# Transformer block with attention, shared expert and routed experts in float32

A Trainium2 kernel in raw Bass, and a series of changes to it. Each change is traced through the code, then its result is given.

`sequences` runs turns 0 to 17 over 16 sequences. Turn `i` projects sequence `i`, runs attention for sequence `i - 1`, and finishes sequence `i - 2` with the output projection, second norm, router and shared expert. Turns 2 to 15 run in a `Fori` loop two at a time, with `par` choosing between the two `xres` buffers. PE fills two dense PSUM banks that scalar and vector drain, gpsimd normalises and scatters routing records into `slots`, and sync loads `xin` and `xres` and stores `x2n` and `out`. Counting semaphores with thresholds computed from the turn number order all of this. `experts` then gathers rows of `x2n` by slot, applies each expert's weights and adds the results into `out`.

## The inputs

The reference program's inputs, by name, type and shape:

~~~text
L0_attn_x: float32 [16, 512, 512]
L0_attn_Wqkv: float32 [512, 1536]
L0_attn_bqkv: float32 [1536]
L0_attn_Wo: float32 [512, 512]
L0_attn_bo: float32 [512]
L0_ffn_router_w: float32 [32, 512]
L0_ffn_e_bias: float32 [32]
L0_ffn_W_gate: float32 [32, 512, 256]
L0_ffn_W_up: float32 [32, 512, 256]
L0_ffn_W_down: float32 [32, 256, 512]
L0_ffn_shared_gate: float32 [512, 512]
L0_ffn_shared_up: float32 [512, 512]
L0_ffn_shared_down: float32 [512, 512]
~~~

## The kernel

This version passes the check below. Parts that the changes do not touch are left out, as marked.

~~~python
from contextlib import ExitStack
import numpy as np
import concourse.bass as bass
from concourse import mybir
F32 = mybir.dt.float32
I32 = mybir.dt.int32
ALU = mybir.AluOpType
ACT = mybir.ActivationFunctionType
AX = mybir.AxisListType
P = 128
BATCH, SEQ, D = 16, 512, 512
TOKENS = BATCH * SEQ
TT = SEQ // P
DK = D // P
HEADS, HD = 16, 32
GH = P // HD
HG = HEADS // GH
STEPS = HG * TT
SCALE = float(HD) ** -0.5
MASKED = -10000.0 / SCALE
EPS = 1e-5
I2 = 512
IB = I2 // P
E, TOPK, NG, TOPG = 32, 4, 8, 3
GE = E // NG
ROUTE_SCALE = 2.5
CAP = (5 * TOKENS // 4 + E - 1) // E
CS = -(-CAP // P)
CAPP = CS * P
LASTC = CAP - (CS - 1) * P
SLOTS = E * CAPP
IE = 256
JB = IE // P
LOW, HIGH = -3.0e38, 3.0e38
GROUPS = ([("out", t, 4) for t in range(TT)] + [("xT", t, 1) for t in range(TT)]
# ... lines 36 to 39 left out
PROJ = ("xT", "q", "k", "v")
N_PROJ = sum(k in PROJ for k, _, _ in GROUPS)
N_TAIL = len(GROUPS) - N_PROJ
SLOTS_STEP = 8
def schedule(proj, tail):
    out, counts, at = [], {True: 0, False: 0}, 0
    for kind, n, pieces in GROUPS:
# ... lines 47 to 50 left out
        at += pieces
    assert at <= STEPS * SLOTS_STEP and len(out) % 2 == 0
    return out
def setup(nc, a, c, ps):
    with ExitStack() as ctx:
        sem = lambda n: ctx.enter_context(nc.semaphore(n))
# ... lines 57 to 71 left out
        def _(sp):
            for w, name in enumerate(("shared_gate", "shared_up", "shared_down")):
                sp.dma_start(raw[w][:, :, :], a[name].rearrange("(i p) d -> p i d", p=P)).then_inc(loaded[w], 16)
            sp.dma_start(rw_raw, a["router_w"]).then_inc(loaded[3], 16)
            sp.dma_start(bqk_raw, a["bqkv"][0:2 * D].rearrange("(f p) -> f p", p=P)).then_inc(loaded[4], 16)
            direct = [
                (c["wqkv"][:, :, :], a["Wqkv"].rearrange("(k p) n -> p k n", p=P)),
                (c["wo"][:, :, :], a["Wo"].rearrange("(k p) n -> p k n", p=P)),
                (c["bv"][:, :], a["bqkv"][2 * D:3 * D].rearrange("(o n) -> o n", o=1).broadcast_to([P, D])),
                (c["bo"][:, :], a["bo"].rearrange("(o n) -> o n", o=1).broadcast_to([P, D])),
                (c["ebias"][:, :], a["e_bias"].rearrange("(o n) -> o n", o=1).broadcast_to([P, E])),
            ]
            for to, of in direct:
                sp.dma_start(to, of).then_inc(direct_loaded, 16)
            sp.wait_ge(direct_loaded, 16 * len(direct))
            sp.wait_ge(filled, 2)
            sp.dma_start(a["slots"].rearrange("(e s) w -> e (s w)", e=E),
                         c["S"][0:E, 0:2, :].rearrange("e a n -> e (a n)")[:, 0:2 * CAPP]).then_inc(tables_written, 16)
            for name in ("x2n", "out"):
                for n in range(CS):
                    sp.dma_start(a[name][TOKENS + n * P:TOKENS + (n + 1) * P, :], c["S"][:, 2, :]).then_inc(tables_written, 16)
            sp.wait_ge(tables_written, 16 * (1 + 2 * CS))
        @block.gpsimd
        def _(pool):
            z = pool.memset(c["ident"][:, :], 0.0)
            pool.memset(c["maskrow"][:, :], 0.0)
            pool.memset(c["before"][:, :], 1.0)
            pool.memset(c["ones"][:, :], 1.0)
            pool.memset(c["half"][:, :], -0.5)
            pool.memset(c["carry"][:, :], 0.0)
            pool.memset(c["gval"][:, :, :], LOW)
            pool.memset(c["grep"][:, :, :], LOW)
            pool.memset(c["mval"][:, :, :], LOW)
            pool.memset(c["erep"][:, :, :], LOW)
            pool.memset(c["S"][:, :, :], 0.0).then_inc(zeroed, 1)
            pool.wait_ge(zeroed, 1)
            pool.affine_select(out=c["ident"][:, :], in_=c["ident"][:, :], compare_op=ALU.not_equal, fill=1.0,
                               base=0, pattern=[[-1, P]], channel_multiplier=1)
            tri = c["maskrow"][:, SEQ - P:SEQ]
            pool.affine_select(out=tri, in_=tri, compare_op=ALU.is_ge, fill=MASKED,
                               base=0, pattern=[[-1, P]], channel_multiplier=1)
            pool.affine_select(out=c["before"][:, :], in_=c["before"][:, :], compare_op=ALU.is_gt, fill=0.0,
                               base=0, pattern=[[1, P]], channel_multiplier=-1)
            pool.iota(c["tok_i"][:, :], pattern=[[P, TT]], base=0, channel_multiplier=1)
            pool.iota(c["eoff_i"][:, :, :], pattern=[[0, TT], [CAPP, E]], base=1, channel_multiplier=0)
            pool.iota(c["fill_i"], pattern=[[P, CS], [1, P]], base=TOKENS, channel_multiplier=0).then_inc(made, 1)
        @block.vector
        def _(dve):
            dve.wait_ge(made, 1)
            dve.tensor_copy(c["tok"][:, :], c["tok_i"][:, :])
            dve.tensor_copy(c["eoff"][:, :, :], c["eoff_i"][:, :, :]).then_inc(filled, 1)
            empty = c["S"][0:E, 0:2, :].rearrange("e a n -> e (a n)")[:, 0:2 * CAPP].rearrange("e (s w) -> e s w", w=2)
            dve.tensor_copy(empty[:, :, 0], c["fill_i"].rearrange("e c p -> e (c p)")).then_inc(filled, 1)
            for n, (w, k) in enumerate(jobs):
                dve.wait_ge(tr_done, n + 1)
                if w < 3:
                    dve.tensor_copy(dst[w][:, k, :], ps["dense"][n % 2][:, :]).then_inc(bank_free[n % 2], 1)
                elif w == 4:
                    dve.tensor_copy(c["bqk"][:, :], ps["dense"][n % 2][:, 0:2 * HG]).then_inc(bank_free[n % 2], 1)
                else:
                    dve.tensor_copy(c["rwT"][:, :, :], ps["dense"][n % 2][:, 0:DK * E].rearrange("p (k e) -> p k e", k=DK)
                                    ).then_inc(bank_free[n % 2], 1)
        @block.tensor
        def _(pe):
            pe.wait_ge(made, 1)
            for n, (w, k) in enumerate(jobs):
                if k == 0:
                    pe.wait_ge(loaded[w], 16)
                if n >= 2:
                    pe.wait_ge(bank_free[n % 2], n // 2)
                bank = ps["dense"][n % 2]
                for i in range(4 if w < 4 else 1):
                    if w == 4:
                        last = pe.transpose(bank[:, 0:2 * HG], bqk_raw, c["ident"][0:2 * HG, 0:2 * HG])
                    elif w < 3:
                        last = pe.transpose(bank[:, i * P:(i + 1) * P], raw[w][:, i, k * P:(k + 1) * P], c["ident"][:, :])
                    else:
                        last = pe.transpose(bank[:, i * E:(i + 1) * E], rw_raw[:, i * P:(i + 1) * P], c["ident"][0:E, 0:E])
                last.then_inc(tr_done, 1)
def sequences(nc, a, c, ps):
    with ExitStack() as ctx:
        sem = lambda n: ctx.enter_context(nc.semaphore(n))
        xin_loaded, xres_loaded = sem("xin_loaded"), sem("xres_loaded")
        x2n_stored, out_stored = sem("x2n_stored"), sem("out_stored")
        slots_scattered = sem("slots_scattered")
        proj_done, tail_done = sem("proj_done"), sem("tail_done")
        x1_ready, gate_used, pos_used = sem("x1_ready"), sem("gate_used"), sem("pos_used")
# ... lines 159 to 165 left out
        rstd1_ready, rstd2_ready = sem("rstd1_ready"), sem("rstd2_ready")
        xres_biased, out_ready = sem("xres_biased"), sem("out_ready")
        sig_exp, sel_ready, dest_ready = sem("sig_exp"), sem("sel_ready"), sem("dest_ready")
        dve_chain, settled = sem("dve_chain"), sem("settled")
        block = ctx.enter_context(nc.Block())
        x_v = a["x"].rearrange("b (t p) d -> b p t d", p=P)
        x2n_v = a["x2n"][0:TOKENS, :].rearrange("(b t p) d -> b p t d", b=BATCH, p=P)
        out_v = a["out"][0:TOKENS, :].rearrange("(b t p) d -> b p t d", b=BATCH, p=P)
        def turns(eng, turn):
            turn(0, 0, True, False, False)
            turn(1, 1, True, True, False)
            with eng.Fori(0, (BATCH - 2) // 2) as pair:
                turn(pair * 2 + 2, 0, True, True, True)
                turn(pair * 2 + 3, 1, True, True, True)
            turn(BATCH, 0, False, True, True)
            turn(BATCH + 1, 1, False, False, True)
        def settle(eng):
            eng.sem_inc(settled, 1)
        def done_wait(eng, i, kind, at):
            if kind in PROJ:
                eng.wait_ge(proj_done, i * N_PROJ + at + 1)
            else:
                eng.wait_ge(tail_done, (i - 2) * N_TAIL + at + 1)
        def read_wait(eng, i, kind, m):
            b = i - 2
            if kind == "out":
                eng.wait_ge(x1_ready, b * TT + m + 1)
            elif kind == "xT":
                eng.wait_ge(xT_ready, i * TT + m + 1)
            elif kind in ("q", "k"):
                eng.wait_ge(qk_ready, i * 2 * HG + 2 * m + (kind == "k") + 1)
            elif kind == "v":
                eng.wait_ge(v_ready, i * TT + m + 1)
            elif kind == "x2T":
                eng.wait_ge(x2T_ready, b * TT + m + 1)
            elif kind == "router":
                eng.wait_ge(sig_exp, b + 1)
            elif kind == "gate":
                eng.wait_ge(gate_used, b * IB + m + 1)
            elif kind == "up":
                eng.wait_ge(h_ready, b * IB + m + 1)
            elif kind == "pos":
                eng.wait_ge(pos_used, b + 1)
            elif kind == "down":
                eng.wait_ge(out_ready, (b + 1) * TT + m + 1)
        @block.sync
        def _(sp):
            def turn(i, par, proj, attn, fin):
                b = i - 2
                if proj:
                    if not (isinstance(i, int) and i == 0):
                        sp.wait_ge(proj_done, (i - 1) * N_PROJ + TT)
                    sp.dma_start(c["xin"][:, :, :], x_v[i]).then_inc(xin_loaded, 16)
                if attn:
                    if fin:
                        sp.wait_ge(xres_biased, (i - 1) * TT)
                        settle(sp)
                    sp.dma_start(c["xres"][1 - par][:, :, :], x_v[i - 1]).then_inc(xres_loaded, 16)
                if fin:
                    sp.wait_ge(ln2_normed, (b + 1) * TT)
                    sp.dma_start(x2n_v[b], c["x2n"][:, :, :]).then_inc(x2n_stored, 16)
                    sp.wait_ge(out_ready, (b + 2) * TT)
                    sp.dma_start(out_v[b], c["xres"][par][:, :, :]).then_inc(out_stored, 16)
                    sp.wait_ge(out_stored, (b + 1) * 16)
                    settle(sp)
            turns(sp, turn)
            sp.wait_ge(x2n_stored, 16 * BATCH)
            sp.wait_ge(out_stored, 16 * BATCH)
        @block.tensor
        def _(pe):
            ident = c["ident"][:, :]
            def dense(i, par, slot, groups, fin):
                hit = [g for g in groups if g[2] <= slot < g[2] + g[3]]
                if not hit:
                    return
                kind, m, first, pieces, pos, at = hit[0]
                k, b = slot - first, i - 2
                bank = ps["dense"][pos % 2]
                if k == 0 and pos >= 2:
                    read_wait(pe, i, *groups[pos - 2][0:2])
                elif k == 0 and not (isinstance(i, int) and i == 0):
                    pe.wait_ge(v_ready, min(i, BATCH) * TT if isinstance(i, int) else i * TT)
                    if fin:
                        pe.wait_ge(out_ready, (b + 1) * TT)
                blk = slice(m * P, (m + 1) * P)
                if kind == "out":
                    if k == 0:
                        pe.wait_ge(o_used, b * STEPS + STEPS - TT + m + 1)
                    last = pe.matmul(bank[:, :], c["aT"][par][:, k, blk], c["wo"][:, k, :], start=k == 0, stop=k == DK - 1)
                elif kind == "xT":
                    pe.wait_ge(ln1_normed, i * TT + m + 1)
                    for j in range(DK):
                        last = pe.transpose(bank[:, j * P:(j + 1) * P], c["xin"][:, m, j * P:(j + 1) * P], ident)
                elif kind in ("q", "k"):
                    if k == 0 and kind == "q" and m == 0:
                        pe.wait_ge(xT_ready, (i + 1) * TT)
                    off = (kind == "k") * D + m * P
                    last = pe.matmul(bank[:, :], c["wqkv"][:, k, off:off + P], c["xT"][:, k, :], start=k == 0, stop=k == DK - 1)
                elif kind == "v":
                    last = pe.matmul(bank[:, :], c["xT"][:, k, blk], c["wqkv"][:, k, 2 * D:3 * D], start=k == 0, stop=k == DK - 1)
                elif kind == "x2T":
                    pe.wait_ge(ln2_normed, b * TT + m + 1)
                    for j in range(DK):
                        last = pe.transpose(bank[:, j * P:(j + 1) * P], c["x2n"][:, m, j * P:(j + 1) * P], ident)
                elif kind == "router":
                    if k == 0:
                        pe.wait_ge(x2T_ready, (b + 1) * TT)
                    for j in range(DK):
                        last = pe.matmul(bank[:, k * E:(k + 1) * E], c["xT"][:, j, k * P:(k + 1) * P], c["rwT"][:, j, :],
                                         start=j == 0, stop=j == DK - 1)
                elif kind in ("gate", "up"):
                    w = c["sgT"] if kind == "gate" else c["suT"]
                    last = pe.matmul(bank[:, :], w[:, k, blk], c["xT"][:, k, :], start=k == 0, stop=k == DK - 1)
                elif kind == "pos":
                    pe.wait_ge(sel_ready, b + 1)
                    sel = c["sel"][:, :, :].rearrange("p t e -> p (t e)")
                    n = TT * E
                    pe.matmul(bank[:, 0:n], c["ones"][:, :], c["carry4"][:, :, :].rearrange("p t e -> p (t e)"), start=True, stop=False)
                    pe.matmul(bank[:, 0:n], c["before"][:, :], sel, start=False, stop=False)
                    for s in range(1, TT):
                        last = pe.matmul(bank[:, s * E:n], c["ones"][:, :], sel[:, 0:n - s * E], start=False, stop=s == TT - 1)
                elif kind == "down":
                    if m == 0:
# ... lines 289 to 292 left out
            def scores(i, par, s):
                hg, qt = divmod(s, TT)
                g = (i - 1) * STEPS + s
                if s == 0:
                    pe.wait_ge(qk_ready, i * 2 * HG)
                if not (isinstance(i, int) and i == 1 and s == 0):
                    pe.wait_ge(masked_done, g * GH)
                for h in range(GH):
# ... lines 301 to 304 left out
            def transpose_probs(i, s, h):
                g = (i - 1) * STEPS + s
                pe.wait_ge(exp_done, g * GH + h + 1)
                if not (isinstance(i, int) and i == 1 and s == 0 and h == 0):
                    pe.wait_ge(pT_copied, g * GH + h)
                for kt in range(s % TT + 1):
                    last = pe.transpose(ps["pT"][:, kt * P:(kt + 1) * P], c["S"][:, h, kt * P:(kt + 1) * P], ident)
                last.then_inc(pT_done, 1)
            def values(i, par, s):
# ... lines 314 to 317 left out
                pe.wait_ge(pT_copied, (g + 1) * GH)
                if not (isinstance(i, int) and i == 1 and s == 0):
                    pe.wait_ge(o_used, g)
                for kt in range(qt + 1):
# ... lines 322 to 327 left out
            def turn(i, par, proj, attn, fin):
                groups = schedule(proj, fin)
                for s in range(STEPS):
                    slot = s * SLOTS_STEP
                    if attn:
                        scores(i, 1 - par, s)
                    dense(i, par, slot, groups, fin)
                    if s == 0 and fin:
                        values(i - 1, par, STEPS - 1)
                    if s > 0 and attn:
                        values(i, 1 - par, s - 1)
                    dense(i, par, slot + 1, groups, fin)
                    dense(i, par, slot + 2, groups, fin)
                    for h in range(GH):
                        if attn:
                            transpose_probs(i, s, h)
                        dense(i, par, slot + 3 + h, groups, fin)
                    dense(i, par, slot + 7, groups, fin)
            turns(pe, turn)
        @block.scalar
        def _(act):
            def copies(i, par, slot, groups):
                hit = [g for g in groups if g[2] + g[3] - 1 == slot]
                if not hit:
                    return
                kind, m, _, _, pos, at = hit[0]
# ... lines 354 to 376 left out
            def copy_probs(i, s, h):
                g = (i - 1) * STEPS + s
                n = (s % TT + 1) * P
                act.wait_ge(pT_done, g * GH + h + 1)
                act.activation(c["pT"][:, h, 0:n], ps["pT"][:, 0:n], ACT.Copy).then_inc(pT_copied, 1)
            def turn(i, par, proj, attn, fin):
                groups = schedule(proj, fin)
                for s in range(STEPS):
                    slot = s * SLOTS_STEP
                    if attn:
                        exp(i, s, 0)
                        exp(i, s, 1)
                    copies(i, par, slot, groups)
                    if attn:
                        exp(i, s, 2)
                        exp(i, s, 3)
                    copies(i, par, slot + 1, groups)
                    copies(i, par, slot + 2, groups)
                    if attn:
                        copy_probs(i, s, 0)
                    copies(i, par, slot + 3, groups)
                    copies(i, par, slot + 4, groups)
                    if attn:
                        copy_probs(i, s, 2)
                    for n in (5, 6, 7):
                        copies(i, par, slot + n, groups)
            turns(act, turn)
        @block.vector
        def _(dve):
            chain = {"turn": 0, "links": 0}
            def link(ins):
                chain["links"] += 1
                ins.then_inc(dve_chain, 1)
                dve.wait_ge(dve_chain, chain["turn"] + chain["links"])
            def statistics(x, stats, mv):
                link(dve.bn_stats(stats, x))
                settle(dve)
                return dve.bn_aggr(mv, stats)
            def route(i):
# ... lines 416 to 429 left out
                link(dve.tensor_tensor(c["gval"][:, :, 0:NG], group(m1), group(m2), ALU.add))
                settle(dve)
                for t in range(TT):
                    last = dve.max(c["top8"][:, t, :], c["gval"][:, t, 0:NG])
                link(last)
                link(dve.tensor_copy(c["grep"][:, :, 0:TOPG], c["top8"][:, :, 0:TOPG]))
                settle(dve)
                for t in range(TT):
                    last = dve.match_replace(c["gout"][:, t, :], c["grep"][:, t, :], c["gval"][:, t, :], HIGH)
                link(last)
                link(dve.tensor_scalar(c["gmask"][:, :, :], c["gout"][:, :, 0:NG], HIGH / 2, None, ALU.is_ge))
                for t in range(TT):
                    last = dve.tensor_tensor(c["mval"][:, t, 0:E].rearrange("p (g e) -> p g e", e=GE),
                                             c["sc"][:, t, :].rearrange("p (g e) -> p g e", e=GE),
                                             c["gmask"][:, t, :].unsqueeze(2).broadcast_to([P, NG, GE]), ALU.mult)
                link(last)
                link(dve.tensor_scalar_add(c["mval"][:, :, 0:E], c["mval"][:, :, 0:E], 0.0))
                settle(dve)
                for t in range(TT):
                    last = dve.max(c["top8"][:, t, :], c["mval"][:, t, 0:E])
                link(last)
                link(dve.tensor_copy(c["erep"][:, :, 0:TOPK], c["top8"][:, :, 0:TOPK]))
                settle(dve)
                for t in range(TT):
                    last = dve.match_replace(c["eout"][:, t, :], c["erep"][:, t, :], c["mval"][:, t, :], HIGH)
                link(last)
                link(dve.tensor_scalar(c["sel"][:, :, :], c["eout"][:, :, 0:E], HIGH / 2, None, ALU.is_ge))
                dve.tensor_copy(c["carry4"][:, :, :], c["carry"][:, :].unsqueeze(1).broadcast_to([P, TT, E])).then_inc(sel_ready, 1)
                link(dve.tensor_tensor(flat(c["wgt"]), flat(c["sig"]), flat(c["sel"]), ALU.mult))
                dve.tensor_reduce(c["count"][:, :], c["sel"][:, :, :].rearrange("p t e -> p e t"), AX.X, ALU.add)
                link(dve.tensor_reduce(c["wsum"][:, :], c["wgt"][:, :, :], AX.X, ALU.add))
                dve.tensor_tensor(c["carry"][:, :], c["carry"][:, :], c["count"][:, :], ALU.add)
                link(dve.tensor_scalar_add(c["wsum"][:, :], c["wsum"][:, :], 1e-20))
                link(dve.reciprocal(c["wsum"][:, :], c["wsum"][:, :]))
                link(dve.tensor_scalar_mul(c["wsum"][:, :], c["wsum"][:, :], ROUTE_SCALE / 2))
                link(dve.tensor_tensor(c["wgt"][:, :, :], c["wgt"][:, :, :], c["wsum"][:, :].unsqueeze(2).broadcast_to([P, TT, E]), ALU.mult))
            def destinations(i, bank, pos):
                flat = lambda t: t[:, :, :].rearrange("p t e -> p (t e)")
                n = TT * E
                dve.scalar_tensor_tensor(flat(c["eout"])[:, 0:n], bank[:, 0:n], float(CAP), flat(c["sel"]), ALU.is_lt, ALU.mult)
                dve.tensor_tensor(flat(c["sc"]), bank[:, 0:n], flat(c["eoff"]), ALU.add).then_inc(pos_used, 1)
                dve.wait_ge(pos_used, i - 1)
                link(dve.tensor_tensor(flat(c["sc"]), flat(c["sc"]), flat(c["eout"])[:, 0:n], ALU.mult))
                settle(dve)
                for t in range(TT):
                    last = dve.max(c["top8"][:, t, :], c["sc"][:, t, :])
                link(last)
                top = c["top8"][:, :, 0:TOPK]
                for t in range(TT):
                    last = dve.tensor_tensor(c["eq"][:, t, :, :], c["sc"][:, t, :].unsqueeze(1).broadcast_to([P, TOPK, E]),
                                             c["top8"][:, t, 0:TOPK].unsqueeze(2).broadcast_to([P, TOPK, E]), ALU.is_equal)
                link(last)
                for t in range(TT):
                    last = dve.tensor_tensor(c["eq"][:, t, :, :], c["eq"][:, t, :, :],
                                             c["wgt"][:, t, :].unsqueeze(1).broadcast_to([P, TOPK, E]), ALU.mult)
                link(last)
                dve.tensor_reduce(c["rec"][:, :, :, 1], c["eq"][:, :, :, :], AX.X, ALU.add)
                dve.tensor_copy(c["rec"][:, :, :, 0], c["tok"][:, :].unsqueeze(2).broadcast_to([P, TT, TOPK]))
                link(dve.tensor_scalar(c["none"][:, :, :], top, 0.5, float(1 << 20), ALU.is_lt, ALU.mult))
                link(dve.scalar_tensor_tensor(c["idxf"][:, :, :], top, -1.0, c["none"][:, :, :], ALU.add, ALU.add))
                link(dve.tensor_copy(c["idx"][:, :, :], c["idxf"][:, :, :]))
                dve.tensor_scalar_add(c["tok"][:, :], c["tok"][:, :], float(SEQ)).then_inc(dest_ready, 1)
            def copies(i, par, slot, groups):
                hit = [g for g in groups if g[2] + g[3] - 1 == slot]
                if not hit:
                    return
                kind, m, _, _, pos, at = hit[0]
                bank, b = ps["dense"][pos % 2], i - 2
                if kind == "out":
                    x1 = c["xres"][par][:, m, :]
                    dve.wait_ge(xres_biased, (b + 1) * TT)
                    done_wait(dve, i, kind, at)
                    dve.tensor_tensor(x1, bank[:, :], x1, ALU.add).then_inc(x1_ready, 1)
                    dve.wait_ge(x1_ready, b * TT + m + 1)
                    statistics(x1, c["stats2"][:, m, :], c["mv2"][:, m, :]).then_inc(ln2_stats, 1)
                elif kind == "v":
                    done_wait(dve, i, kind, at)
                    dve.tensor_tensor(c["v"][par][:, m, :], bank[:, :], c["bv"][:, :], ALU.add).then_inc(v_ready, 1)
                elif kind == "router":
                    route(i)
                elif kind == "gate":
                    dve.wait_ge(tanh_ready, b * IB + m + 1)
                    dve.scalar_tensor_tensor(c["hT"][:, m, :], c["hT"][:, m, :], 1.0, bank[:, :], ALU.add, ALU.mult).then_inc(gate_used, 1)
                elif kind == "up":
                    done_wait(dve, i, kind, at)
                    dve.wait_ge(gate_used, b * IB + m + 1)
                    dve.tensor_tensor(c["hT"][:, m, :], c["hT"][:, m, :], bank[:, :], ALU.mult).then_inc(h_ready, 1)
                elif kind == "pos":
                    done_wait(dve, i, kind, at)
                    destinations(i, bank, pos)
                elif kind == "down":
                    done_wait(dve, i, kind, at)
                    x1 = c["xres"][par][:, m, :]
                    dve.scalar_tensor_tensor(x1, bank[:, :], 0.5, x1, ALU.mult, ALU.add).then_inc(out_ready, 1)
            def mask(i, s, h):
                g = (i - 1) * STEPS + s
                n = (s % TT + 1) * P
                if h == 0:
                    dve.wait_ge(scores_done, g + 1)
                if not (isinstance(i, int) and i == 1 and s == 0):
                    dve.wait_ge(pT_done, (g - 1) * GH + h + 1)
                settle(dve)
                dve.tensor_tensor_reduce(out=c["S"][:, h, 0:n], in0=ps["scores"][h][:, 0:n], in1=c["maskrow"][:, SEQ - n:SEQ],
                                         scale=-SCALE, scalar=HIGH, op0=ALU.add, op1=ALU.min,
# ... lines 534 to 539 left out
            def denominators(i, s):
                g = (i - 1) * STEPS + s
                dve.wait_ge(exp_done, (g + 1) * GH)
                if not (isinstance(i, int) and i == 1 and s == 0):
                    dve.wait_ge(o_done, g)
                dve.reciprocal(c["rden"][:, :, :], c["den"][:, :].unsqueeze(2).broadcast_to([P, GH, HD])).then_inc(rden_ready, 1)
# ... lines 546 to 551 left out
            def turn(i, par, proj, attn, fin):
                groups = schedule(proj, fin)
                chain["links"] = 0
                for s in range(STEPS):
                    slot = s * SLOTS_STEP
                    if attn:
                        for h in range(GH):
                            mask(i, s, h)
                    copies(i, par, slot, groups)
                    if s == 0 and fin:
                        normalise(i - 1, par, STEPS - 1)
                    if s > 0 and attn:
                        normalise(i, 1 - par, s - 1)
                    copies(i, par, slot + 1, groups)
                    copies(i, par, slot + 2, groups)
                    if attn:
                        copy_probs(i, s, 1)
                    for n in (3, 4, 5):
                        copies(i, par, slot + n, groups)
                    if attn:
                        copy_probs(i, s, 3)
                        denominators(i, s)
                    for n in (6, 7):
                        copies(i, par, slot + n, groups)
                    if proj and s < 2:
                        for t in (2 * s, 2 * s + 1):
                            if t == 0:
                                dve.wait_ge(xin_loaded, (i + 1) * 16)
                            statistics(c["xin"][:, t, :], c["stats1"][:, t, :], c["mv1"][:, t, :]).then_inc(ln1_stats, 1)
                chain["turn"] += chain["links"]
            def counted(i, par, proj, attn, fin):
                if isinstance(i, int):
                    turn(i, par, proj, attn, fin)
                else:
                    start = chain.setdefault("loop", chain["turn"])
                    chain["turn"] = (i - 2) * LINKS + start
                    turn(i, par, proj, attn, fin)
                    assert chain["links"] == LINKS, chain["links"]
                    chain["turn"] = start + (BATCH - 2) * LINKS
            dve.sem_inc(out_ready, TT)
            turns(dve, counted)
        @block.gpsimd
        def _(pool):
            def norm(x, to, mv, rstd, done, count):
                settle(pool)
                pool.tensor_scalar(mv[:, 1:2], mv[:, 1:2], EPS, None, ALU.add).then_inc(rstd, 1)
                pool.wait_ge(rstd, count * 2 - 1)
                pool.tensor_tensor(mv[:, 1:2], mv[:, 1:2], c["half"][:, :], ALU.pow).then_inc(rstd, 1)
                pool.wait_ge(rstd, count * 2)
                settle(pool)
                pool.tensor_scalar(to, x, mv[:, 0:1], mv[:, 1:2], ALU.subtract, ALU.mult).then_inc(done, 1)
            def turn(i, par, proj, attn, fin):
                b = i - 2
                for t in range(TT):
                    if proj:
                        pool.wait_ge(ln1_stats, i * TT + t + 1)
                        norm(c["xin"][:, t, :], c["xin"][:, t, :], c["mv1"][:, t, :], rstd1_ready, ln1_normed, i * TT + t + 1)
                    if fin:
                        pool.wait_ge(ln2_stats, b * TT + t + 1)
                        norm(c["xres"][par][:, t, :], c["x2n"][:, t, :], c["mv2"][:, t, :], rstd2_ready, ln2_normed, b * TT + t + 1)
                if attn:
                    pool.wait_ge(xres_loaded, (i) * 16)
                    for t in range(TT):
                        xt = c["xres"][1 - par][:, t, :]
                        pool.tensor_tensor(xt, xt, c["bo"][:, :], ALU.add).then_inc(xres_biased, 1)
                if fin:
                    pool.wait_ge(dest_ready, b + 1)
                    settle(pool)
                    for t in range(TT):
                        for k in range(TOPK):
                            pool.indirect_dma_start(
                                out=a["slots"], out_offset=bass.IndirectOffsetOnAxis(ap=c["idx"][:, t, k:k + 1], axis=0),
                                in_=c["rec"][:, t, k, :], in_offset=None, bounds_check=SLOTS - 1,
                                oob_is_err=False).then_inc(slots_scattered, 16)
                    pool.wait_ge(x2n_stored, (b + 1) * 16)
                    settle(pool)
                    pool.wait_ge(slots_scattered, (b + 1) * (TT * TOPK * 16))
                    settle(pool)
            turns(pool, turn)
def experts(nc, a, e_, ps):
    with ExitStack() as ctx:
        sem = lambda n: ctx.enter_context(nc.semaphore(n))
        table_loaded, table_split, table_T, table_ready = sem("table_loaded"), sem("table_split"), sem("table_T"), sem("table_ready")
        idx_ready = sem("idx_ready")
        gathered = [sem("gathered0"), sem("gathered1")]
        w_loaded = [sem("w_loaded0"), sem("w_loaded1")]
        xT_done, xT_copied = sem("ex_xT_done"), sem("ex_xT_copied")
        gu_done, tanh_ready, h_ready = sem("ex_gu_done"), sem("ex_tanh_ready"), sem("ex_h_ready")
        y_done, y_ready, y_added = sem("y_done"), sem("y_ready"), sem("y_added")
        wcol_ready, settled = sem("wcol_ready"), sem("ex_settled")
        block = ctx.enter_context(nc.Block())
        def settle(eng):
            eng.sem_inc(settled, 1)
        rows = lambda ch: P if ch < CS - 1 else LASTC
        def pairs(eng, expert):
            expert(0, 0, True, True)
            expert(1, 1, True, True)
            with eng.Fori(1, E // 2 - 1) as pair:
                expert(pair * 2, 0, False, True)
                expert(pair * 2 + 1, 1, False, True)
            expert(E - 2, 0, False, True)
            expert(E - 1, 1, False, False)
        def use(e, q):
            return (e // 2 + 1) if isinstance(e, int) else None
        @block.sync
        def _(sp):
            sp.dma_start(e_["table"][:, :], a["slots"].rearrange("(r s) w -> r (s w)", s=P)).then_inc(table_loaded, 16)
            def load(e, q):
                sp.dma_start(e_["wg"][q][:, :, :], a["W_gate"].rearrange("e (k p) n -> e p k n", p=P)[e]).then_inc(w_loaded[q], 16)
                sp.dma_start(e_["wu"][q][:, :, :], a["W_up"].rearrange("e (k p) n -> e p k n", p=P)[e]).then_inc(w_loaded[q], 16)
                sp.dma_start(e_["wd"][q][:, :, :], a["W_down"].rearrange("e (j p) n -> e p j n", p=P)[e]).then_inc(w_loaded[q], 16)
            load(0, 0)
            def expert(e, q, first, succ):
                if succ:
                    if not (isinstance(e, int) and e == 0):
                        sp.wait_ge(y_done, e * CS)
                    load(e + 1, 1 - q)
            pairs(sp, expert)
        @block.gpsimd
        def _(pool):
            pool.wait_ge(table_ready, 2)
            def gather(e, q):
                pool.tensor_copy(e_["idx"][q][:, :], e_["tok"][:, bass.ds(e * CS, CS)]).then_inc(idx_ready, 1)
                pool.wait_ge(idx_ready, e + 1)
                settle(pool)
                for ch in range(CS):
                    r = rows(ch)
                    pool.indirect_dma_start(
                        out=e_["xg"][q][0:r, ch, :], out_offset=None, in_=a["x2n"],
                        in_offset=bass.IndirectOffsetOnAxis(ap=e_["idx"][q][0:r, ch:ch + 1], axis=0)).then_inc(gathered[q], 16)
            gather(0, 0)
            def expert(e, q, first, succ):
                if succ:
                    if not (isinstance(e, int) and e == 0):
                        pool.wait_ge(xT_done, e * CS)
                        pool.wait_ge(y_added, e * CS * 16)
                    settle(pool)
                    gather(e + 1, 1 - q)
                pool.wait_ge(y_ready, (e + 1) * CS)
                if not (isinstance(e, int) and e == 0):
                    pool.wait_ge(y_added, e * CS * 16)
                settle(pool)
                for ch in range(CS):
                    r = rows(ch)
                    pool.indirect_dma_start(
                        out=a["out"], out_offset=bass.IndirectOffsetOnAxis(ap=e_["idx"][q][0:r, ch:ch + 1], axis=0),
                        in_=e_["y"][q][0:r, ch, :], in_offset=None, compute_op=ALU.add).then_inc(y_added, 16)
            pairs(pool, expert)
            pool.wait_ge(y_added, E * CS * 16)
        @block.tensor
        def _(pe):
# ... lines 703 to 706 left out
            def transposes(e, q):
                pe.wait_ge(gathered[q], uses[q](e))
                for ch in range(CS):
                    r, m = rows(ch), e * CS + ch
                    if not (isinstance(e, int) and m < 2):
                        pe.wait_ge(xT_copied, m - 1)
                    settle(pe)
                    bank = [ps["pT"], ps["o"]][(q * CS + ch) % 2]
                    for k in range(DK):
# ... lines 716 to 719 left out
            def expert(e, q, first, succ):
                pe.wait_ge(w_loaded[q], uses[q](e))
                pe.wait_ge(xT_copied, (e + 1) * CS)
                if not (isinstance(e, int) and e == 0):
                    pe.wait_ge(h_ready, e * 2 * JB)
                for j in range(JB):
# ... lines 726 to 732 left out
                for ch in range(CS):
                    r, m = rows(ch), e * CS + ch
                    if not (isinstance(e, int) and m < 2):
                        pe.wait_ge(y_ready, m - 1)
                    for j in range(JB):
# ... lines 738 to 744 left out
        def _(act):
            def copies(e, q):
                for ch in range(CS):
                    r, m = rows(ch), e * CS + ch
                    act.wait_ge(xT_done, m + 1)
                    bank = [ps["pT"], ps["o"]][(q * CS + ch) % 2]
                    act.activation(e_["xT"][:, :, ch * P:ch * P + r], bank[:, :].rearrange("p (k t) -> p k t", k=DK)[:, :, 0:r],
                                   ACT.Copy).then_inc(xT_copied, 1)
            copies(0, 0)
            def expert(e, q, first, succ):
                for j in range(JB):
                    act.wait_ge(gu_done, e * 2 * JB + 2 * j + 1)
                    act.activation(e_["hT"][:, j, :], ps["scores"][2 * j][:, 0:CAP], ACT.Tanh, scale=0.5).then_inc(tanh_ready, 1)
                if succ:
                    copies(e + 1, 1 - q)
            pairs(act, expert)
        @block.vector
        def _(dve):
# ... lines 763 to 770 left out
            def expert(e, q, first, succ):
# ... lines 772 to 779 left out
                dve.wait_ge(wcol_ready, e + 1)
                if not first:
                    dve.wait_ge(y_added, (e - 1) * CS * 16)
                for ch in range(CS):
# ... lines 784 to 788 left out
LINKS = 54
def transformer_block(nc, a):
    with ExitStack() as ctx:
        def pb(name):
            return ctx.enter_context(nc.psum_tensor(name, [P, 512], F32))
        ps = {"scores": [pb(f"scores{g}") for g in range(GH)], "pT": pb("pT_ps"), "o": pb("o_ps"),
              "dense": [pb("dense0"), pb("dense1")]}
        ident = ctx.enter_context(nc.sbuf_tensor("ident", [P, P], F32))
        with ExitStack() as first:
            def sb(name, shape, dt=F32):
                return first.enter_context(nc.sbuf_tensor(name, shape, dt))
# ... lines 800 to 821 left out
            c["gval"], c["gout"] = sb("gval", [P, TT, NG + 8 - TOPG]), sb("gout", [P, TT, NG + 8 - TOPG])
            c["mval"], c["eout"] = sb("mval", [P, TT, E + 8 - TOPK]), sb("eout", [P, TT, E + 8 - TOPK])
            c["grep"], c["erep"], c["top8"] = sb("grep", [P, TT, 8]), sb("erep", [P, TT, 8]), sb("top8", [P, TT, 8])
            c["gmask"] = sb("gmask", [P, TT, NG])
            c["carry"], c["count"], c["wsum"] = sb("carry", [P, E]), sb("count", [P, E]), sb("wsum", [P, TT])
            c["eq"] = sb("eq", [P, TT, TOPK, E])
            c["rec"] = sb("rec", [P, TT, TOPK, 2])
            c["none"], c["idxf"], c["idx"] = sb("none", [P, TT, TOPK]), sb("idxf", [P, TT, TOPK]), sb("idx", [P, TT, TOPK], I32)
            c["tok"], c["tok_i"] = sb("tok", [P, TT]), sb("tok_i", [P, TT], I32)
            c["eoff_i"] = c["wgt"][:, :, :].bitcast(I32)
# ... lines 832 to 834 left out
        with ExitStack() as second:
            def sb2(name, shape, dt=F32):
                return second.enter_context(nc.sbuf_tensor(name, shape, dt))
# ... lines 838 to 845 left out
_INS = {"x": "L0_attn_x", "Wqkv": "L0_attn_Wqkv", "bqkv": "L0_attn_bqkv", "Wo": "L0_attn_Wo", "bo": "L0_attn_bo",
# ... lines 847 to 849 left out
def kernel(**inputs):
# ... lines 851 to 854 left out
    for short, name in _INS.items():
        arrays[f"in_{short}"] = np.ascontiguousarray(inputs[name])
        a[short] = nc.dram_tensor(f"in_{short}", arrays[f"in_{short}"].shape, F32, kind="ExternalInput").ap()
    a["out"] = nc.dram_tensor("out_0", (TOKENS + CAPP, D), F32, kind="ExternalOutput").ap()
    a["x2n"] = nc.dram_tensor("x2n_dram", (TOKENS + CAPP, D), F32, kind="Internal").ap()
    a["slots"] = nc.dram_tensor("slots_dram", (SLOTS, 2), F32, kind="Internal").ap()
    transformer_block(nc, a)
    r = _run(nc, [arrays], core_ids=[0])
    return np.asarray(r.results[0]["out_0"])[:TOKENS].reshape(BATCH, SEQ, D)
~~~

## The check

Each version is built for the chip and then run in the instruction-level simulator with its race detector on. The run must end, and the outputs must be finite and agree with the reference within bounds. A version can fail by a data race (a PSUM bank conflict among them), a semaphore race, a deadlock, NaN or inf, wrong values, a read of memory that it has not written, or a refusal by the build. The simulator fills memory that was never written with NaN and refuses most reads of bytes that still belong to an earlier tile.

## Change 1, to the kernel above

~~~diff
--- before.py
+++ after.py
@@ -588,7 +588,6 @@
                     turn(i, par, proj, attn, fin)
                     assert chain["links"] == LINKS, chain["links"]
                     chain["turn"] = start + (BATCH - 2) * LINKS
-            dve.sem_inc(out_ready, TT)
             turns(dve, counted)
         @block.gpsimd
         def _(pool):
@@ -607,6 +606,8 @@
                         pool.wait_ge(ln1_stats, i * TT + t + 1)
                         norm(c["xin"][:, t, :], c["xin"][:, t, :], c["mv1"][:, t, :], rstd1_ready, ln1_normed, i * TT + t + 1)
                     if fin:
+                        if t == 0:
+                            pool.wait_ge(x2n_stored, b * 16)
                         pool.wait_ge(ln2_stats, b * TT + t + 1)
                         norm(c["xres"][par][:, t, :], c["x2n"][:, t, :], c["mv2"][:, t, :], rstd2_ready, ln2_normed, b * TT + t + 1)
                 if attn:
~~~

The change removes `dve.sem_inc(out_ready, TT)` ahead of the vector turns and makes gpsimd wait on `x2n_stored` before the first `ln2` norm of each turn. Two things are to be checked: whether every `out_ready` threshold in `sync`, `dense` and `read_wait` is reachable from the "down" increments issued before it, and whether `c["x2n"]` is rewritten only after its previous store has read it.

With the line gone, `out_ready` is raised only by the "down" branch on vector, four times per `fin` turn. The first `fin` turn is `i` = 2 with `b` = 0. The turn's first dense group has `pos` below 2, so PE runs `pe.wait_ge(out_ready, (b + 1) * TT)`, threshold 4, with the count at 0.

The four "down" increments for `b` = 0 need PSUM sums that PE issues later in this same turn. Vector cannot get there either: turn 1 issued `values` for steps 0 to 14 only, and the sixteenth, `values(i - 1, par, STEPS - 1)`, stands behind the halted `dense` call. Step 0 of vector's turn 2 needs it, as `dve.wait_ge(o_done, g)` with `g` = 16 shows. PE and vector wait on each other.

Sync's `(b + 2) * TT` is a second fault, 68 against 64 increments at `b` = 15, but sync stops earlier at `ln2_normed`, which needs PE's "out" sums. `c["x2n"]` is safe: `pool.wait_ge(x2n_stored, (b + 1) * 16)` already closes every `fin` turn. The program deadlocks.

Verdict: it deadlocks.

Result: the version deadlocked.

~~~text
DeadlockException: Deadlock detected!
simulate(): machine quiescent with 8 timeline(s) still parked — deadlock:
  Core 0: DVE waits for PE, PE waits for DVE.
  The program has branches, so an instruction said to be still to come may never run.
  Core 0: DVE is stuck at I-5950 (TensorCopy, kernel.py:550): o_done (Sem135) is 15 and must be >= 16. PE I-1112 (Matmult, kernel.py:327) would add 1, but comes 20 instructions after I-10069, where PE is stuck; 48 more instructions would add to it.
  Core 0: PE is stuck at I-10069 (FusedRegOps, just before kernel.py:254): out_ready (Sem144) is 0 and must be >= 4. DVE I-6792 (TensorScalarPtr, kernel.py:523) would add 1, but comes 522 instructions after I-5950, where DVE is stuck; 15 more instructions would add to it.
[cut]
~~~

## Change 2, to the kernel above

~~~diff
--- before.py
+++ after.py
@@ -207,7 +207,7 @@
             elif kind == "pos":
                 eng.wait_ge(pos_used, b + 1)
             elif kind == "down":
-                eng.wait_ge(out_ready, (b + 1) * TT + m + 1)
+                eng.wait_ge(out_ready, b * TT + m + 1)
         @block.sync
         def _(sp):
             def turn(i, par, proj, attn, fin):
@@ -224,10 +224,8 @@
                 if fin:
                     sp.wait_ge(ln2_normed, (b + 1) * TT)
                     sp.dma_start(x2n_v[b], c["x2n"][:, :, :]).then_inc(x2n_stored, 16)
-                    sp.wait_ge(out_ready, (b + 2) * TT)
+                    sp.wait_ge(out_ready, (b + 1) * TT)
                     sp.dma_start(out_v[b], c["xres"][par][:, :, :]).then_inc(out_stored, 16)
-                    sp.wait_ge(out_stored, (b + 1) * 16)
-                    settle(sp)
             turns(sp, turn)
             sp.wait_ge(x2n_stored, 16 * BATCH)
             sp.wait_ge(out_stored, 16 * BATCH)
@@ -246,7 +244,7 @@
                 elif k == 0 and not (isinstance(i, int) and i == 0):
                     pe.wait_ge(v_ready, min(i, BATCH) * TT if isinstance(i, int) else i * TT)
                     if fin:
-                        pe.wait_ge(out_ready, (b + 1) * TT)
+                        pe.wait_ge(out_ready, b * TT)
                 blk = slice(m * P, (m + 1) * P)
                 if kind == "out":
                     if k == 0:
@@ -475,6 +473,8 @@
                     last = dve.max(c["top8"][:, t, :], c["sc"][:, t, :])
                 link(last)
                 top = c["top8"][:, :, 0:TOPK]
+                if not (isinstance(i, int) and i == 2):
+                    dve.wait_ge(slots_scattered, (i - 2) * TT * TOPK * 16)
                 for t in range(TT):
                     last = dve.tensor_tensor(c["eq"][:, t, :, :], c["sc"][:, t, :].unsqueeze(1).broadcast_to([P, TOPK, E]),
                                              c["top8"][:, t, 0:TOPK].unsqueeze(2).broadcast_to([P, TOPK, E]), ALU.is_equal)
@@ -588,7 +588,6 @@
                     turn(i, par, proj, attn, fin)
                     assert chain["links"] == LINKS, chain["links"]
                     chain["turn"] = start + (BATCH - 2) * LINKS
-            dve.sem_inc(out_ready, TT)
             turns(dve, counted)
         @block.gpsimd
         def _(pool):
@@ -607,6 +606,8 @@
                         pool.wait_ge(ln1_stats, i * TT + t + 1)
                         norm(c["xin"][:, t, :], c["xin"][:, t, :], c["mv1"][:, t, :], rstd1_ready, ln1_normed, i * TT + t + 1)
                     if fin:
+                        if t == 0:
+                            pool.wait_ge(x2n_stored, b * 16)
                         pool.wait_ge(ln2_stats, b * TT + t + 1)
                         norm(c["xres"][par][:, t, :], c["x2n"][:, t, :], c["mv2"][:, t, :], rstd2_ready, ln2_normed, b * TT + t + 1)
                 if attn:
@@ -623,11 +624,8 @@
                                 out=a["slots"], out_offset=bass.IndirectOffsetOnAxis(ap=c["idx"][:, t, k:k + 1], axis=0),
                                 in_=c["rec"][:, t, k, :], in_offset=None, bounds_check=SLOTS - 1,
                                 oob_is_err=False).then_inc(slots_scattered, 16)
-                    pool.wait_ge(x2n_stored, (b + 1) * 16)
-                    settle(pool)
-                    pool.wait_ge(slots_scattered, (b + 1) * (TT * TOPK * 16))
-                    settle(pool)
             turns(pool, turn)
+            pool.wait_ge(slots_scattered, BATCH * TT * TOPK * 16)
 def experts(nc, a, e_, ps):
     with ExitStack() as ctx:
         sem = lambda n: ctx.enter_context(nc.semaphore(n))
~~~

The change drops the initial `out_ready` increment, lowers its thresholds by `TT`, and moves or removes per-turn waits on `out_stored`, `x2n_stored` and `slots_scattered`. Two things are to be checked: whether the reload of `c["xres"][1 - par]` is ordered after the `out_v` store that reads it, and whether `c["rec"]` and `c["idx"]` are rewritten only after the preceding scatters finish.

At turn `i` the load fills `c["xres"][1 - par]`; the last store from that buffer is the previous turn's `out_v` store, issued earlier by sync. Both move `[128, 4, 512]` between HBM and SBUF on sync's queue, split by partition over the same 16 engines. The Trainium skill, "DMA: Bandwidth & Descriptors", says that within one engine's queue a later descriptor's completion implies an earlier one has finished reading. Reading is all the store does to `xres`, so the reload follows it. Vector and gpsimd left the buffer before that store, through `out_ready` at `(b + 1) * TT` and `ln2_normed`. Four "down" increments per turn meet the lowered thresholds.

Each `fin` turn issues 4 × 4 scatters of 16, so 256. Before writing `c["rec"]` or `c["idx"]`, vector waits for `(i - 2) * TT * TOPK * 16`, the total of every earlier turn. This turn's scatters need `dest_ready`, raised after those writes, so they cannot fill the count. The closing gpsimd wait covers all 4096. `c["x2n"]` is rewritten only after `pool.wait_ge(x2n_stored, b * 16)`, which counts every earlier store.

Verdict: it passes the check.

Result: the version passed the check.

## Change 3, on top of change 2

~~~diff
--- before.py
+++ after.py
@@ -218,8 +218,7 @@
                     sp.dma_start(c["xin"][:, :, :], x_v[i]).then_inc(xin_loaded, 16)
                 if attn:
                     if fin:
-                        sp.wait_ge(xres_biased, (i - 1) * TT)
-                        settle(sp)
+                        sp.wait_ge(out_stored, (b) * 16)
                     sp.dma_start(c["xres"][1 - par][:, :, :], x_v[i - 1]).then_inc(xres_loaded, 16)
                 if fin:
                     sp.wait_ge(ln2_normed, (b + 1) * TT)
~~~

Before the load of `c["xres"][1 - par]`, the sync engine now waits on `out_stored` in place of `xres_biased`, and the `settle` there is removed. Two things are to be checked: whether the `out_stored` threshold covers the last store that read that buffer, and whether consecutive loads stay ordered so that gpsimd's `xres_loaded` wait identifies a single completed load.

At turn `i`, `b * 16` counts stores 0 to `b - 1`. Store `b - 1` was issued in turn `i - 1`, whose `par` is this turn's `1 - par`, so it read the buffer now being loaded. The threshold covers the last store, and the first place holds.

The load of turn 1 brings `xres_loaded` to 16, and gpsimd's `pool.wait_ge(xres_loaded, (i) * 16)` in turn 1 asks for 16. In turn 2, `b` is 0, so `sp.wait_ge(out_stored, (b) * 16)` asks for 0 and holds nothing. Sync's other wait there, `proj_done` at `N_PROJ + TT`, shows that turn 1's "xT" groups are done. They need gpsimd's `ln1` norms, which stand before its `xres_loaded` wait. Nothing shows that this wait has passed.

So the second load, into `xres[1]`, can be in flight with the first, into `xres[0]`, on one semaphore. The Trainium skill, "DMA: Bandwidth & Descriptors", says each engine posts its own increments, so early ones of the later transfer can fill the count. Gpsimd may pass 16 with `xres[0]` incomplete: a semaphore race.

Verdict: it fails with a semaphore race.

Result: the version failed with a semaphore race.

~~~text
SemaphoreRace: SP (I-253) increments semaphore 114:xres_loaded from 16 to 32 and is not ordered after Pool (I-8572)'s wait for it >= 16, which can be met by SP (I-224) (incremented it to 16) and also by this update: on hardware the wait may pass after either.
~~~

## Change 4, to the kernel above

~~~diff
--- before.py
+++ after.py
@@ -588,7 +588,6 @@
                     turn(i, par, proj, attn, fin)
                     assert chain["links"] == LINKS, chain["links"]
                     chain["turn"] = start + (BATCH - 2) * LINKS
-            dve.sem_inc(out_ready, TT)
             turns(dve, counted)
         @block.gpsimd
         def _(pool):
~~~

The change removes `dve.sem_inc(out_ready, TT)`, which the vector engine ran before its turns, and leaves all waits as they are. Two things are to be checked: whether sync's `out_ready` wait for `(b + 2) * TT` is reachable from the increments of `down` alone, and whether the `out_ready` waits in `dense` and `read_wait` are met by increments that do not depend on them.

After the removal `out_ready` rises only in the "down" branch: 4 per `fin` turn, 16 such turns, 64 in all. Sync asks for `(b + 2) * TT`, which is 8 at `b` = 0 and 68 at `b` = 15. The last can never be met. Sync meets this wait only after `sp.wait_ge(ln2_normed, (b + 1) * TT)`, and those norms follow the "out" sums that PE has to produce in turn 2.

PE stops before producing them. In turn 2 the first dense group has `pos` below 2, so `pe.wait_ge(out_ready, (b + 1) * TT)` asks for 4 while the count is 0. Those four increments belong to "down" of `b` = 0, whose matmuls come later in PE's own turn 2.

Vector is held as well. PE issued `values` for steps 0 to 14 in turn 1; the sixteenth, `values(i - 1, par, STEPS - 1)`, stands behind the halted `dense(i, par, slot, groups, fin)`. Vector's step 0 needs that result, as `denominators` waits for `o_done` at `g` = 16. PE waits for vector and vector for PE, so the program deadlocks.

Verdict: it deadlocks.

Result: the version deadlocked.

~~~text
DeadlockException: Deadlock detected!
simulate(): machine quiescent with 8 timeline(s) still parked — deadlock:
  Core 0: DVE waits for PE, PE waits for DVE.
  The program has branches, so an instruction said to be still to come may never run.
  Core 0: DVE is stuck at I-5950 (TensorCopy, kernel.py:550): o_done (Sem135) is 15 and must be >= 16. PE I-1112 (Matmult, kernel.py:327) would add 1, but comes 20 instructions after I-10063, where PE is stuck; 48 more instructions would add to it.
  Core 0: PE is stuck at I-10063 (FusedRegOps, just before kernel.py:254): out_ready (Sem144) is 0 and must be >= 4. DVE I-6792 (TensorScalarPtr, kernel.py:523) would add 1, but comes 522 instructions after I-5950, where DVE is stuck; 15 more instructions would add to it.
[cut]
~~~

## Change 5, on top of change 2

~~~diff
--- before.py
+++ after.py
@@ -218,6 +218,8 @@
                     sp.dma_start(c["xin"][:, :, :], x_v[i]).then_inc(xin_loaded, 16)
                 if attn:
                     if fin:
+                        sp.wait_ge(out_stored, (b) * 16)
+                        settle(sp)
                         sp.wait_ge(xres_biased, (i - 1) * TT)
                         settle(sp)
                     sp.dma_start(c["xres"][1 - par][:, :, :], x_v[i - 1]).then_inc(xres_loaded, 16)
~~~

The change adds a wait on `out_stored` and a `settle` ahead of the existing `xres_biased` wait before sync reloads `c["xres"][1 - par]`. Two things are to be checked: whether the threshold `b * 16` covers the previous turn's `out_v` store from that buffer, and whether that store can complete without any work that depends on the delayed load.

In turn `i`, sync has issued exactly `b` = `i - 2` `out_v` stores, one in each of turns 2 to `i - 1`, each adding 16. The threshold `b * 16` is therefore the full total, with no later store in flight that could fill it. The last of them, in turn `i - 1`, used `c["xres"][par]` with that turn's `par`, which is `1 - par` now. Its read of the buffer is over before the load is issued. At `b` = 0 the threshold is 0, and no store has yet read a buffer.

The awaited store precedes the new wait in sync's own stream. Its conditions, `ln2_normed` and `out_ready` at the previous turn's `(b + 1) * TT`, were met before it was issued, and a transfer already issued waits for no engine's work. The `xin` load of turn `i` also stands ahead of the wait, so projection work is not held back.

The kept `xres_biased` wait at `(i - 1) * TT` counts the previous turn's four biases, which follow gpsimd's `xres_loaded` wait. Two `xres` loads therefore never share that count.

Verdict: it passes the check.

Result: the version passed the check.

## Change 6, on top of change 5

~~~diff
--- before.py
+++ after.py
@@ -226,8 +226,10 @@
                 if fin:
                     sp.wait_ge(ln2_normed, (b + 1) * TT)
                     sp.dma_start(x2n_v[b], c["x2n"][:, :, :]).then_inc(x2n_stored, 16)
-                    sp.wait_ge(out_ready, (b + 1) * TT)
+                    sp.wait_ge(out_ready, (b + 2) * TT)
                     sp.dma_start(out_v[b], c["xres"][par][:, :, :]).then_inc(out_stored, 16)
+                    sp.wait_ge(out_stored, (b + 1) * 16)
+                    settle(sp)
             turns(sp, turn)
             sp.wait_ge(x2n_stored, 16 * BATCH)
             sp.wait_ge(out_stored, 16 * BATCH)
@@ -475,8 +477,6 @@
                     last = dve.max(c["top8"][:, t, :], c["sc"][:, t, :])
                 link(last)
                 top = c["top8"][:, :, 0:TOPK]
-                if not (isinstance(i, int) and i == 2):
-                    dve.wait_ge(slots_scattered, (i - 2) * TT * TOPK * 16)
                 for t in range(TT):
                     last = dve.tensor_tensor(c["eq"][:, t, :, :], c["sc"][:, t, :].unsqueeze(1).broadcast_to([P, TOPK, E]),
                                              c["top8"][:, t, 0:TOPK].unsqueeze(2).broadcast_to([P, TOPK, E]), ALU.is_equal)
~~~

The change raises sync's `out_ready` threshold to `(b + 2) * TT`, adds an in-turn `out_stored` wait, and removes the vector engine's `slots_scattered` wait in `destinations`. Two things are to be checked: whether `out_ready` can reach that threshold before sync's later DMAs are needed, and whether `c["rec"]` and `c["idx"]` are rewritten only after the scatters reading them complete.

The version it starts from has no opening increment of `out_ready`; only "down" raises it, four per `fin` turn. In turn 2, `b` = 0, sync now asks for `(b + 2) * TT`, which is 8. Turn 2 supplies 4, and the other four belong to turn 3.

Turn 3 cannot supply them. Its `xin` load is issued by sync, which is held inside turn 2. Loads of turns 0, 1 and 2 leave `xin_loaded` at 48, while vector at the end of step 0 of turn 3 runs `dve.wait_ge(xin_loaded, (i + 1) * 16)`, threshold 64. The "down" copies of turn 3 come later: the four "out" groups alone take 16 slots and step 0 covers 8. Sync waits for vector's "down", and vector waits for sync's load. That is a deadlock.

At the second place, with the `slots_scattered` wait gone from `destinations`, gpsimd's sole wait for scatters stands after all turns. Turn 3 could rewrite `c["rec"]` and `c["idx"]` while turn 2's scatters read them. That is a second fault, but vector stops in step 0, before the `destinations` of turn 3.

Verdict: it deadlocks.

Result: the version deadlocked.

~~~text
DeadlockException: Deadlock detected!
simulate(): machine quiescent with 8 timeline(s) still parked — deadlock:
  Core 0: DVE waits for SP, SP waits for DVE.
  The program has branches, so an instruction said to be still to come may never run.
  Core 0: DVE is stuck at I-6957 (BNStats, kernel.py:414): xin_loaded (Sem113) is 48 and must be >= 64. SP I-245 (DMACopy, kernel.py:218) adds 16 on each pass of its loop, and SP is stuck in that loop at I-268; 1 more instruction would add to it.
  Core 0: SP is stuck at I-268 (DMACopy, kernel.py:230): out_ready (Sem144) is 4 and must be >= 8. DVE I-6800 (TensorScalarPtr, kernel.py:525) adds 1 on each pass of its loop, and DVE is stuck in that loop at I-6957; 15 more instructions would add to it.
[cut]
~~~

## Change 7, on top of change 5

~~~diff
--- before.py
+++ after.py
@@ -626,8 +626,11 @@
                                 out=a["slots"], out_offset=bass.IndirectOffsetOnAxis(ap=c["idx"][:, t, k:k + 1], axis=0),
                                 in_=c["rec"][:, t, k, :], in_offset=None, bounds_check=SLOTS - 1,
                                 oob_is_err=False).then_inc(slots_scattered, 16)
+                    pool.wait_ge(x2n_stored, (b + 1) * 16)
+                    settle(pool)
+                    pool.wait_ge(slots_scattered, (b + 1) * (TT * TOPK * 16))
+                    settle(pool)
             turns(pool, turn)
-            pool.wait_ge(slots_scattered, BATCH * TT * TOPK * 16)
 def experts(nc, a, e_, ps):
     with ExitStack() as ctx:
         sem = lambda n: ctx.enter_context(nc.semaphore(n))
~~~

The change makes gpsimd wait on `x2n_stored` and `slots_scattered` at the end of each `fin` turn and removes its single `slots_scattered` wait after `turns`. Two things are to be checked: whether the last turn's wait covers every scatter into `slots` before `experts` reads it, and whether the in-turn waits can be met without work that gpsimd itself has yet to issue.

Each `fin` turn issues `TT * TOPK` = 16 scatters adding 16 each, so 256. The in-turn threshold `(b + 1) * (TT * TOPK * 16)` counts every scatter issued so far. In turn 17, `b` is 15 and it is 4096, the same number as the removed `BATCH * TT * TOPK * 16`. It is still gpsimd's last semaphore wait in `sequences`, so all scatters have landed before gpsimd leaves that block and `experts` loads its table from `slots`.

For `x2n_stored` at `(b + 1) * 16`, sync's store of this turn needs `ln2_normed` at `(b + 1) * TT`. Gpsimd issued those four norms earlier in the same turn. Ahead of the store, sync needs `proj_done` from the previous turn's "xT" groups and `xres_biased` at `(i - 1) * TT`, which rest on gpsimd's previous turn, and `out_stored` at `b * 16`, from a store already issued. None of it follows the new wait.

The scatters are issued just above their wait, after `dest_ready`, and need nothing further. A later store needs the next turn's norms, and later scatters the next `dest_ready` wait, both behind these waits in gpsimd's stream. Neither count can be filled early.

Verdict: it passes the check.

Result: the version passed the check.
